# A change to a kernel

A Trainium2 kernel in raw Bass. Each change is traced through the code before it is run; then its result is given, and at the end why.

## The kernel

This version passes the check below. Parts that the changes do not touch are left out, as marked.

~~~python
import itertools
from contextlib import ExitStack, contextmanager
import concourse.bass as bass
import numpy as np
from concourse import mybir
F32 = mybir.dt.float32
I32 = mybir.dt.int32
U32 = mybir.dt.uint32
ALU = mybir.AluOpType
ACT = mybir.ActivationFunctionType
AX = mybir.AxisListType
P = 128
T = 1024
D = 256
KB = D // P
NT = T // P
SEQ = 64
SEQS = T // SEQ
LOADED = 16
CREDIT = 2
# ... lines 21 to 23 left out
EXPERTS = 8
TILES = 2 * T // P + EXPERTS - 1
PEER_KEYS = 64
PEER_TOP = 8
PEER_EXPERTS = 512
LAYERS = 8
class Chain:
    def __init__(self, eng, sem, passed):
        self.eng, self.sem, self.passed, self.base, self.n = eng, sem, passed, 0, 0
    def step(self, ins):
        ins.then_inc(self.sem, 1)
        self.n += 1
        self.eng.wait_ge(self.sem, self.base + self.n)
# ... lines 37 to 39 left out
    def wait(self):
        self.eng.wait_ge(self.sem, self.base + self.n)
# ... lines 42 to 44 left out
    def apart(self):
        self.eng.sem_inc(self.passed, 1)
# ... lines 47 to 53 left out
        self.base, self.n = start + trips * per, 0
class Core:
    def __init__(self, nc, ctx, dram):
        self.nc, self.ctx, self.dram = nc, ctx, dram
# ... lines 58 to 62 left out
    def sem(self, name):
        return self.ctx.enter_context(self.nc.semaphore(name))
    def give_back(self, sems, count):
        self.spare += [(s, count) for s in sems]
# ... lines 67 to 69 left out
    def count_masks(self, n):
        self.masks_made += n
        return self.masks_made - n
# ... lines 73 to 78 left out
        self.buf, self.width, self.at = buf, width, 0
# ... lines 80 to 91 left out
def bc(ap, axis, n):
    shape = list(ap.shape)
    return ap.unsqueeze(axis).broadcast_to(shape[:axis] + [n] + shape[axis:])
def shared(nc, ctx, dram):
    k = Core(nc, ctx, dram)
    k.X = k.sb("X", [P, NT, D])
    k.CTXT = k.sb("CTXT", [P, KB, T])
    k.XNT = k.sb("XNT", [P, KB, T])
    k.xs = [k.sb(f"xs{p}", [P, D]) for p in (0, 1)]
    k.xT = [k.sb(f"xT{p}", [P, KB, P]) for p in (0, 1)]
# ... lines 102 to 105 left out
    k.ident = k.sb("ident", [P, P])
    k.ones = k.sb("ones", [P, P])
# ... lines 108 to 112 left out
    k.zeros = k.sb("zeros", [P, P])
    k.half = k.sb("half", [P, 1])
# ... lines 115 to 119 left out
    k.bank = k.ctx.enter_context(nc.psum_tensor("bank", [P, 8, 512], F32))
    k.big = k.sb("big", [P, 38200])
    k.arena_buf, k.early, k.late = k.big[:, 0:16200], k.big[:, 16200:29400], k.big[:, 29400:38200]
    k.sh_g, k.sh_u, k.sh_d = k.sb("shared_g", [P, KB, 352]), k.sb("shared_u", [P, KB, 352]), k.sb("shared_d", [P, 3, D])
    k.gates = k.sb("gates", [P, 2, KB, EXPERTS])
# ... lines 125 to 130 stand in the diff
    k.passed = k.sem("passed")
    k.ln_var = k.sem("ln_var")
    k.ln_rstd = k.sem("ln_rstd")
    k.ln_out = k.sem("ln_out")
    k.xt_ps = k.sem("xt_ps")
    k.xt_sb = k.sem("xt_sb")
    k.CONST = 12
    return k
def constants(k):
    def pool(e):
        e.memset(k.ident[:, :], 0.0).then_inc(k.const, 1)
        e.memset(k.ones[:, :], 1.0).then_inc(k.const, 1)
# ... lines 143 to 148 left out
        e.memset(k.half[:, :], -0.5).then_inc(k.const, 1)
        e.memset(k.zeros[:, :], 0.0).then_inc(k.const, 1)
# ... lines 151 to 153 left out
        e.affine_select(out=k.ident[:, :], in_=k.ident[:, :], compare_op=ALU.not_equal, fill=1.0,
                        base=0, pattern=[[-1, P]], channel_multiplier=1).then_inc(k.const, 1)
        e.affine_select(out=k.tri[:, :], in_=k.tri[:, :], compare_op=ALU.is_ge, fill=0.0,
                        base=-1, pattern=[[1, P]], channel_multiplier=-1).then_inc(k.const, 1)
        e.affine_select(out=k.lower[:, :, :], in_=k.lower[:, :, :], compare_op=ALU.is_ge, fill=0.0,
                        base=-1, pattern=[[1, EXPERTS], [-1, EXPERTS]], channel_multiplier=0)\
# ... lines 160 to 165 left out
        e.affine_select(out=k.strips[:, 0], in_=k.strips[:, 0], compare_op=ALU.is_ge, fill=0.0, base=0,
                        pattern=[[-32, 4], [-8, 4]], channel_multiplier=1)
        e.affine_select(out=k.strips[:, 1], in_=k.strips[:, 1], compare_op=ALU.not_equal, fill=1.0, base=0,
                        pattern=[[-32, 4], [-1, 4]], channel_multiplier=1)
        e.affine_select(out=k.col8[:, :, :], in_=k.col8[:, :, :], compare_op=ALU.is_ge, fill=0.0, base=0,
                        pattern=[[-8, 4], [1, 32]], channel_multiplier=0).then_inc(k.strip_ok, 1)
        e.wait_ge(k.strip_ok, 2)
        e.affine_select(out=k.strips[:, 0], in_=k.strips[:, 0], compare_op=ALU.is_ge, fill=0.0, base=7,
# ... lines 174 to 184 stand in the diff
        e.wait_ge(k.const, k.CONST)
        e.wait_ge(k.strip_ok, 3)
        e.tensor_reduce(k.strip8[:, :], k.strips[:, 0].rearrange("p r j -> p j r"), AX.X, ALU.add)
        e.tensor_reduce(k.strip1[:, :], k.strips[:, 1].rearrange("p r j -> p j r"), AX.X, ALU.add)\
# ... lines 189 to 191 left out
def ln_stats_dve(e, k, ch, t, p):
    ch.step_fixed(e.bn_stats(k.st[p][:, :], k.X[:, t, :]))
    ch.step(e.bn_aggr(k.mv[p][:, :], k.st[p][:, :]))
    e.tensor_scalar(k.ve[p][:, :], k.mv[p][:, 1:2], LN_EPS, None, ALU.add).then_inc(k.ln_var, 1)
def ln_rstd_pool(e, k, at, p):
    e.wait_ge(k.ln_var, at + 1)
    e.tensor_tensor(k.rstd[p][:, :], k.ve[p][:, :], k.half[:, :], ALU.pow).then_inc(k.ln_rstd, 1)
def ln_norm_dve(e, k, at, t, p):
    e.wait_ge(k.ln_rstd, at + 1)
    e.wait_ge(k.xt_ps, at + 1)
    return e.tensor_scalar(k.xs[p][:, :], k.X[:, t, :], k.mv[p][:, 0:1], k.rstd[p][:, 0:1],
                           ALU.subtract, ALU.mult)
def ln_pair_dve(e, k, ch, at0, i):
    for p in (0, 1):
        ln_stats_dve(e, k, ch, i * 2 + p, p)
    for p in (0, 1):
        ln_norm_dve(e, k, i * 2 + (at0 + p), i * 2 + p, p).then_inc(k.ln_out, 1)
def pairs_ahead(ch, per, normalise, body):
    for i in range(NT // 2 - 1):
        body(i, lambda: normalise(i + 1))
    body(NT // 2 - 1, lambda: None)
def ln_tiles_dve(e, k, ch, at0, free=None, then=None):
# ... lines 214 to 216 left out
    def body(i, ahead):
        for p in (0, 1):
            if free:
                free(i, p)
            ln_norm_dve(e, k, i * 2 + (at0 + p), i * 2 + p, p).then_inc(k.ln_out, 1)
        ahead()
        if then:
            for p in (0, 1):
                then(i, p)
    stats(0)
    pairs_ahead(ch, 4, stats, body)
def ln_turn_pe(e, k, at, p, b):
    e.wait_ge(k.ln_out, at + 1)
    e.wait_ge(k.xt_sb, at + 1)
    for kb in range(KB):
        ins = e.transpose(k.bank[:, b, kb * P:(kb + 1) * P], k.xs[p][:, kb * P:(kb + 1) * P],
                          k.ident[:, :])
    ins.then_inc(k.xt_ps, 1)
def ln_copy_act(e, k, at, dst, b):
    e.wait_ge(k.xt_ps, at + 1 + CREDIT)
    e.copy(dst, k.bank[:, b, 0:D].rearrange("p (k m) -> p k m", k=KB)).then_inc(k.xt_sb, 1)
def qdq_dve(e, ch, src, dst, s3):
    am, s, rs = s3[:, 0:1], s3[:, 1:2], s3[:, 2:3]
    ch.step(e.tensor_reduce(am, src, AX.X, ALU.max, apply_absolute_value=True))
    ch.step(e.tensor_scalar(s, am, 1.0 / 127.0, 1e-8, ALU.mult, ALU.max))
    ch.step(e.reciprocal(rs, s))
    ch.step(e.tensor_scalar(dst, src, rs, 127.0, ALU.mult, ALU.min))
    ch.step(e.tensor_scalar(dst, dst, -127.0, ROUND, ALU.max, ALU.add))
    return e.tensor_scalar(dst, dst, ROUND, s, ALU.subtract, ALU.mult)
QDQ_STEPS = 5
def mm(e, out, pairs, start=True, stop=True):
    for n, (a, b) in enumerate(pairs):
        ins = e.matmul(out, a, b, start=start and n == 0, stop=stop and n == len(pairs) - 1)
# ... lines 250 to 461 stand in the diff
    a = ra.rearrange("p (g i j) -> p g i j", i=n, j=n)[:, 0:groups]
    b = rb.rearrange("p (g i j) -> p g i j", i=n, j=n)[:, 0:groups]
    ch.mark(e.tensor_tensor(a, bc(s, 2, n), bc(s, 3, n), ALU.is_gt))
    ch.step(e.tensor_tensor(b, bc(s, 2, n), bc(s, 3, n), ALU.is_equal))
    ch.step(e.tensor_tensor(b, b, bc(k.lower[:, 0:n, 0:n], 1, groups), ALU.mult))
# ... lines 467 to 473 left out
def experts(k, l, F, chunk, row, base, shared_expert, prefix):
    E = EXPERTS
    NC = F // chunk
# ... lines 477 to 482 left out
    at0, done0 = 8 * l, LOADED + 8 * l
# ... lines 484 to 489 left out
    A = Arena(k.big[:, low:3384], 3384 - low)
# ... lines 491 to 495 left out
    pos, pt, pr = [A.take(2, NT) for _ in range(3)]
# ... lines 497 to 501 left out
    A = Arena(k.big[:, low:3384], 3384 - low)
# ... lines 503 to 506 left out
        A = Arena(k.big[:, 3384:16200], 16200 - 3384)
# ... lines 508 to 522 left out
        S = {n: k.sem("m_" + n) for n in MOE_SEMS}
        k.moe, k.moe_at = S, {n: 0 for n in MOE_SEMS}
    S, start = k.moe, dict(k.moe_at)
# ... lines 526 to 533 left out
    if shared_expert:
        GU, HT, Y, XT = (4, 5), (6, 7), (0, 1), (2, 3)
    else:
        GU, HT, Y, XT = (0, 0), (4, 4), (6, 6), (7, 7)
# ... lines 538 to 540 left out
    def tell(ins, name, n=1):
        return ins.then_inc(S[name], n)
    def sp(e):
# ... lines 544 to 552 left out
        for x, d in order:
            if d:
                e.wait_ge(k.x_tile, LOADED + 8 * min(d, l))
# ... lines 556 to 559 left out
        for t in range(NT):
            e.wait_ge(k.ln_out, at0 + t + 1)
# ... lines 562 to 585 left out
    def dve(e):
        ch = k.chain(e, "dve")
# ... lines 588 to 599 left out
        tell(e.tensor_tensor(LG, lg, bc(mxr, 2, E), ALU.subtract), "mx")
# ... lines 601 to 671 left out
        def turned(s):
            after(e, "ht_ps", s + 1)
            tell(e.tensor_copy(hT[s % 2][:, 4:NB], k.bank[:, HT[0] + 1, 0:(NB - 4) * P]
                               .rearrange("p (b m) -> p b m", m=P)), "ht_dve")
        def result(s):
            after(e, "y_ps", s + 1)
            if s >= YS:
                after(e, f"y_st{s % YS}", 16 * (s // YS))
            tell(e.tensor_copy(ys[s % YS], k.bank[:, Y[s % 2], 0:D]), "y_sb")
# ... lines 681 to 694 left out
    def act(e):
        for t in range(NT):
            e.wait_ge(k.xt_ps, at0 + t + 1 + CREDIT)
            dst = k.XNT[:, :, t * P:(t + 1) * P] if shared_expert else k.xT[t % 2][:, :, :]
# ... lines 699 to 713 left out
        def rows(s):
            after(e, "xgt_ps", s + 1)
            if s >= 2:
                after(e, "gu_ps", s - 1)
            tell(e.copy(xgT[s % 2], k.bank[:, XT[s % 2], 0:D].rearrange("p (k m) -> p k m", k=KB)), "xgt_sb")
# ... lines 719 to 725 left out
        def turned(s):
            after(e, "ht_ps", s + 1)
            if s >= 1 + LAG:
                after(e, "y_ps", s - LAG)
            n = min(NB, 4)
            tell(e.copy(hT[s % 2][0:row, 0:n], k.bank[0:row, HT[s % 2], 0:n * P].rearrange("p (b m) -> p b m", m=P)),
                 "ht_act")
# ... lines 733 to 751 left out
        bank = k.bank
# ... lines 753 to 807 left out
        at = {}
        def turn(s):
            after(e, f"xg{s % RING}", 16 * (s // RING + 1))
            if s >= 2 or (s >= 1 and not LAG):
                after(e, "xgt_sb", s - LAG)
            for kb in range(KB):
                ins = e.transpose(bank[:, XT[s % 2], kb * P:(kb + 1) * P], xg[:, s % RING, kb * P:(kb + 1) * P], k.ident[:, :])
            tell(ins, "xgt_ps")
# ... lines 816 to 864 left out
    return dict(sp=sp, pool=pool, dve=dve, act=act, pe=pe)
def attention_wide(k, l):
    H, HD = 16, 128
    HALF = T // 2
    at0, done0 = 8 * l, LOADED + 8 * l
    A = Arena(k.arena_buf, 16200)
    W = Arena(k.late, 8800)
    w3 = [W.take(3, KB, HD) for _ in (0, 1)]
    wo = [W.take(D) for _ in (0, 1)]
    qT = [A.take(T) for _ in (0, 1)]
    kT = [A.take(T) for _ in (0, 1)]
# ... lines 876 to 878 left out
    pT = A.take(NT, P)
    cT = A.take(T)
    mx, sm, ri = A.take(NT), A.take(NT), A.take(NT)
    S = {n: k.sem("a2_" + n) for n in
         ("w0", "w1", "o0", "o1", "s_ps", "d_sb", "p_sb", "pb", "qk_ps", "qk_sb", "v_ps", "v_sb", "pt_ps",
          "pt_act", "pt_dve", "wo_ps", "wo_sb", "c_ps", "c_sb")}
    wsem, osem = [S["w0"], S["w1"]], [S["o0"], S["o1"]]
    g = k.dram
    masks0 = k.count_masks(1)
# ... lines 888 to 914 left out
        ch = k.chain(e, "dve")
# ... lines 916 to 926 left out
            e.tensor_tensor(s_sb, s, bc(mx, 2, SEQ), ALU.subtract).then_inc(S["d_sb"], 1)
# ... lines 928 to 998 left out
        bank = k.bank
# ... lines 1000 to 1015 left out
        def scores(h, p):
            e.wait_ge(S["qk_sb"], h * 4 + (4 + 2))
            for t in range(NT):
                for b in (0, 1):
                    c = slice((2 * t + b) * SEQ, (2 * t + b + 1) * SEQ)
                    ins = e.matmul(bank[b * SEQ:(b + 1) * SEQ, SB_, t * SEQ:(t + 1) * SEQ], qT[p][:, c], kT[p][:, c],
                                   start=True, stop=True)
            ins.then_inc(S["s_ps"], 1)
# ... lines 1024 to 1029 left out
        def out_proj(h, p, half, last=False):
# ... lines 1031 to 1049 left out
        def head(h, p, half, first=False, last=False):
# ... lines 1051 to 1062 left out
        head(0, 0, 0, first=True)
# ... lines 1064 to 1068 left out
    return dict(sp=sp, pool=pool, dve=dve, act=act, pe=pe)
class Stages:
    def __init__(self, sem, *names):
        self.sem, self.names = sem, names
# ... lines 1073 to 1080 left out
def lora_mixture(k, l):
    E, R = EXPERTS, 16
    at0, done0 = 8 * l, LOADED + 8 * l
    A = Arena(k.arena_buf, 16200)
    W = Arena(k.late[:, 2100:4100], 2000)
# ... lines 1086 to 1088 left out
    bias, gb = W.take(D), W.take(E)
# ... lines 1090 to 1096 left out
    tmp = [A.take(D) for _ in (0, 1)]
# ... lines 1098 to 1103 left out
        for dst, src in ((ga, g["l3_ga"]), (wt, g["l3_w"]), (lb, g["l3_b"]),
                         (bias, g["l3_bias"].partition_broadcast(P)), (gb, g["l3_gb"].partition_broadcast(P))):
# ... lines 1106 to 1111 left out
        ch = k.chain(e, "dve")
# ... lines 1113 to 1147 left out
        bank = k.bank
# ... lines 1149 to 1163 left out
    return dict(sp=sp, pool=pool, dve=dve, act=act, pe=pe)
def retention(k, l):
    H, HD = 2, 128
    at0, done0 = 8 * l, LOADED + 8 * l
    A = Arena(k.arena_buf, 16200)
    W = Arena(k.late[:, 4100:6900], 2800)
# ... lines 1170 to 1176 left out
    V, WR = A.take(NT, D), A.take(NT, D)
# ... lines 1178 to 1182 left out
    masks0 = k.count_masks(1)
# ... lines 1184 to 1187 left out
    one = k.sem("r4_scores")
# ... lines 1189 to 1195 left out
        for dst, src in ((wh, g["r4_wh"]), (wg, g["r4_wg"]), (wo, g["r4_wo"]), (dn, g["r4_decay"]),
                         (gam, g["r4_gamma"].partition_broadcast(P)), (bet, g["r4_beta"].partition_broadcast(P))):
# ... lines 1198 to 1212 left out
        ch = k.chain(e, "dve")
# ... lines 1214 to 1266 left out
        bank = k.bank
        e.wait_ge(ld, 16 * 6)
        S = bank[:, SB_, 0:H * SEQ]
# ... lines 1270 to 1321 left out
    return dict(sp=sp, pool=pool, dve=dve, act=act, pe=pe)
# ... lines 1323 to 1329 left out
def feature_attention(k, l):
    G = 8
    J = 4
    R = 32
    RG = P // R
# ... lines 1335 to 1342 left out
    at0, done0 = 8 * l, LOADED + 8 * l
    masks0 = k.count_masks(10)
    A, B = Arena(k.big[:, 3384:16200], 16200 - 3384), Arena(k.late, 8800)
# ... lines 1346 to 1354 left out
    rec, tmp = A.take(D), A.take(D)
    names = ("ld", "cm", "xm", "cv", "s_ps", "mx", "nt_ps", "nm", "t_ps", "ex", "v_ps", "vs", "o_ps", "od", "v_sb")
    S, start = k.again(names)
# ... lines 1358 to 1368 left out
        def keys(t):
            if t >= 2:
                after(e, "s_ps", STEPS * UNITS * (t - 1))
            e.tensor_tensor(cm[t % 2], bc(cr[:, t], 1, J), bc(k.strip8[:, :], 2, D), ALU.mult).then_inc(S["cm"], 1)
        def queries(t):
            e.wait_ge(k.ln_out, at0 + t + 1)
            if t >= 2:
                after(e, "t_ps", 2 * UNITS * (t - 1))
            e.tensor_tensor(xm[t % 2], bc(k.xs[t % 2][:, :], 1, J), bc(k.strip8[:, :], 2, D), ALU.mult)\
                .then_inc(S["xm"], 1)
        def places(p):
            return cv[p].rearrange("p k (h j) c -> p (k h) j c", j=2)
        def values(t):
            if t >= 2:
                after(e, "v_ps", UNITS * (t - 1))
            for kb in range(KB):
                src = k.CTXT[:, kb, t * P:(t + 1) * P].rearrange("p (h j c) -> p h j c", j=2, c=G)
                for j in (0, 1):
                    ins = e.tensor_copy(places(t % 2)[:, kb * G:(kb + 1) * G, j, 2 * G * j:2 * G * j + G], src[:, :, j])
            ins.then_inc(S["cv"], 1)
# ... lines 1389 to 1409 left out
        ch = k.chain(e, "dve")
# ... lines 1411 to 1427 left out
            e.tensor_tensor(tmp, od[:, 0:D], rec, ALU.mult).then_inc(S["v_sb"], 1)
# ... lines 1429 to 1456 left out
        def maxima(t):
            after(e, "nt_ps", t + 1)
            if t >= 2:
                after(e, "t_ps", 2 * UNITS * (t - 1))
            e.copy(nT[t % 2], k.bank[:, NTB, 0:D]).then_inc(S["nm"], 1)
        def exps(u):
            for n, pair in enumerate((B_, A_)):
                after(e, "t_ps", 2 * u + n + 1)
                if u >= 2 and n == 0:
                    after(e, "v_ps", u - 1)
                r = slice(strips(pair)[0], strips(pair)[1] + 1)
                e.activation(pt[u % 2][:, r].rearrange("p r j n -> p r (j n)"), k.bank[:, r, :], ACT.Exp,
                             scale=float(G) ** -0.5).then_inc(S["ex"], 1)
# ... lines 1470 to 1492 left out
        bank = k.bank
# ... lines 1494 to 1586 left out
    return dict(sp=sp, pool=pool, dve=dve, act=act, pe=pe)
def peer_mlp(k, l):
    I = 1024
    K, TOP, NE = PEER_KEYS, PEER_TOP, PEER_EXPERTS
# ... lines 1591 to 1594 left out
    at0, done0 = 8 * l, LOADED + 8 * l
    A = Arena(k.arena_buf, 16200)
    W = Arena(k.early, 13200)
    wq = W.take(KB, P)
    keys = W.take(2, K)
# ... lines 1600 to 1602 left out
    qT = A.take(T)
# ... lines 1604 to 1612 left out
    sm, ri = [[A.take(1) for _ in (0, 1)] for _ in range(2)]
# ... lines 1614 to 1617 left out
    wp = [A.take(NE) for _ in (0, 1)]
# ... lines 1619 to 1623 left out
    S = {n: k.sem("p7_" + n) for n in names}
    g = k.dram
    masks0 = k.count_masks(2)
    OUT = 7
    def rows(j, h):
        return g["out"].rearrange("(j p h) d -> j h p d", p=P, h=2)[bass.ds(j, 1), h].rearrange("j p d -> p (j d)")
    def sp(e):
        e.wait_ge(k.x_tile, LOADED + 8 * min(l, 6))
        for dst, src in ((wq, g["p7_q"]), (keys, g["p7_keys"]), (wgu, g["p7_gu"]), (de, g["p7_de"]),
                         (ue, g["p7_ue"]), (dn, g["p7_dn"])):
# ... lines 1634 to 1645 left out
    def pool(e):
        e.iota(iota64, pattern=[[1, TOP * TOP]], base=0, channel_multiplier=0, allow_small_or_imprecise_dtypes=True)\
            .then_inc(k.masks, 1)
        e.iota(iota512, pattern=[[1, NE]], base=0, channel_multiplier=0, allow_small_or_imprecise_dtypes=True)\
# ... lines 1650 to 1654 left out
        def tile_x(u, p, first=False):
# ... lines 1656 to 1659 left out
            else:
                src = k.XNT[:, :, bass.ds((u - p) * P, 2 * P)].rearrange("p k (m h) -> p k m h", h=2)[:, :, :, p]
            e.tensor_copy(xt[p], src).then_inc(S["xt"], 1)
        ch = Chain(e, S["wp"], k.passed)
# ... lines 1664 to 1684 left out
    def dve(e):
        ch = k.chain(e, "dve")
# ... lines 1687 to 1737 left out
        def turned(u, p, c):
            e.wait_ge(S["t_ps"], u * 3 + (c + 1))
            e.tensor_copy(hT[p][:, c], k.bank[:, 5 + c % 2, :].rearrange("p (b m) -> p b m", m=P))\
                .then_inc(S["t_dve"], 1)
# ... lines 1742 to 1773 left out
    def act(e):
# ... lines 1775 to 1787 left out
        def turned(u, p):
            e.wait_ge(S["t_ps"], u * 3 + 2)
            e.copy(hT[p][:, 1], k.bank[:, 6, :].rearrange("p (b m) -> p b m", m=P)).then_inc(S["t_act"], 1)
# ... lines 1791 to 1807 left out
    def pe(e):
        bank = k.bank
# ... lines 1810 to 1814 left out
        for n in (0, 1):
            mm(e, bank[:, n, :], [(wq[:, kb], k.XNT[:, kb, 512 * n:512 * n + 512]) for kb in range(KB)])\
                .then_inc(S["q_ps"], 1)
        e.wait_ge(S["q_sb"], 2)
        for u in range(NT):
# ... lines 1820 to 1824 left out
            if u >= NT - 2:
                ins.then_inc(S["q_ps"], 1)
# ... lines 1827 to 1839 left out
        def turn(u, p, c, first=False):
# ... lines 1841 to 1852 left out
        def down(u, p, first=False):
            e.wait_ge(S["t_act"], u + 1)
            e.wait_ge(S["t_dve"], u * 2 + 2)
            if not first:
                e.wait_ge(k.x_tile, u + done0)
            mm(e, bank[:, OUT, 0:D], [(hT[p][:, b // 4, b % 4], dn[:, b] if b < IB else ue[:, b - IB])
                                      for b in range(IB + EB)]).then_inc(S["o_ps"], 1)
# ... lines 1860 to 1873 left out
    return dict(sp=sp, pool=pool, dve=dve, act=act, pe=pe, stores=True)
# ... lines 1875 to 1884 left out
def later_layers(a, rows, cols):
# ... lines 1886 to 1913 left out
    sel = np.zeros((2, 2, 4, 2, 2, 8, 4, 2, 2, 8), np.float32)
    for part, jp, r, j, c in itertools.product(range(2), range(2), range(4), range(2), range(8)):
        sel[part, jp, r, j, part, c, r, jp, j, c] = 1.0
    ind = np.tile(np.eye(4, dtype=np.float32), (8, 1)).reshape(8, 4, 4)
    ind = np.concatenate([ind[0:1], np.zeros((7, 4, 4), np.float32)]).reshape(32, 4)
    ind = np.repeat(np.tile(ind, (4, 1))[:, :, None], P, axis=2)
    g["f6_tables"] = np.concatenate([sel.reshape(4, P, P).transpose(1, 0, 2), ind], axis=1)
    return g
def program(nc, dram, out, which=range(LAYERS)):
    with ExitStack() as ctx:
        dram = dict(dram, xn=nc.dram_tensor("xn", (T, D), F32, kind="Internal").ap(),
                    yg=nc.dram_tensor("yg", (TILES * P, D), F32, kind="Internal").ap(),
                    xd=nc.dram_tensor("xd", (T, D), F32, kind="Internal").ap(), out=out)
        k = shared(nc, ctx, dram)
        stages = [constants(k)] + [MAKERS[l](k, n) for n, l in enumerate(which)]
        out_st = k.sem("out_st")
# ... lines 1930 to 1943 stand in the diff
            e.wait_ge(k.x_tile, LOADED + 8 * (len(stages) - 1))
            e.dma_start(out.rearrange("(t p) d -> p t d", p=P), k.X[:, :, :]).then_inc(out_st, 16)
# ... lines 1946 to 1958 left out
def laid_out(a):
    def rows(w):
        return w.reshape(-1, P, w.shape[1]).transpose(1, 0, 2)
    def cols(v):
        return v.reshape(-1, P).T
    ctx = a["ctx_2048"].reshape(T, D)
    g = dict(x=a["x"].reshape(T, D), ctx=ctx, ctxT=rows(ctx.T))
# ... lines 1966 to 1972 stand in the diff
    import concourse.bacc as bacc
    from concourse.bass_utils import run_bass_kernel_spmd
    a = {n: np.asarray(v) for n, v in inputs.items()}
    nc = bacc.Bacc("TRN2", target_bir_lowering=False, num_devices=1)
    arrays, dram = {}, {}
    for name, v in laid_out(a).items():
        arrays[name] = np.ascontiguousarray(v)
        dram[name] = nc.dram_tensor(name, v.shape, mybir.dt.from_np(v.dtype), kind="ExternalInput").ap()
# ... lines 1981 to 1984 left out
~~~

## The check

Each version is built for the chip and then run in the instruction-level simulator with its race detector on. The run must end, and the outputs must be finite and agree with the reference within bounds. A version can fail by a data race, a semaphore race, a deadlock, NaN or inf, wrong values, a read of memory that it has not written, or a refusal by the build. The simulator fills memory that was never written with NaN and refuses most reads of bytes that still belong to an earlier tile.

## Change 1, to the kernel above

~~~diff
--- before.py
+++ after.py
@@ -125,6 +125,7 @@
     k.bias0 = k.sb("bias0", [P, D + 4])
     k.moe, k.moe_at = None, None
     k.x_tile = k.sem("x_tile")
+    k.x_first = k.sem("x_first")
     k.ctx_ld = k.sem("ctx_ld")
     k.const = k.sem("const")
     k.masks = k.sem("masks")
@@ -174,11 +175,9 @@
                         pattern=[[32, 4], [8, 4]], channel_multiplier=-1)
         e.affine_select(out=k.col8[:, :, :], in_=k.col8[:, :, :], compare_op=ALU.is_ge, fill=0.0, base=7,
                         pattern=[[8, 4], [-1, 32]], channel_multiplier=0).then_inc(k.strip_ok, 1)
-        e.wait_ge(k.ctx_ld, 16)
     def pe(e):
         e.sem_inc(k.xt_ps, CREDIT)
         e.wait_ge(k.const, k.CONST)
-        e.wait_ge(k.ctx_ld, 16)
     def act(e):
         e.sem_inc(k.xt_sb, CREDIT)
     def dve(e):
@@ -250,212 +249,325 @@
     return ins
 def attention_qdq(k, l):
     H, HD = 16, 16
-    HB = P // HD
+    HP, RG, R = H // 2, 4, 32
     at0 = 8 * l
     done0 = LOADED + 8 * l
     A = Arena(k.arena_buf, 16200)
-    W = Arena(k.early, 13200)
+    W = Arena(k.early, 3472)
     wn = [W.take(KB, D) for _ in range(2)]
     wT = [W.take(KB, D) for _ in range(2)]
     wk, wv = W.take(KB, D), W.take(KB, D)
-    bv, bp, bqk = W.take(D), k.bias0[:, 0:D], k.bias0[:, D:D + 4]
-    mask = A.take(HB, SEQ)
-    kbd = [A.take(KB, 2, HB, SEQ) for _ in (0, 1)]
+    bv, bp, bqk = W.take(HP, 2, HD), k.bias0[:, 0:D], k.bias0[:, D:D + 4]
+    head = A.take(RG * 2)
+    odd, bkm = A.take(2), A.take(KB, 2)
+    kbd = [A.take(KB, 2, 2, SEQ) for _ in (0, 1)]
     qT = [A.take(KB, P) for _ in (0, 1)]
-    kT = [A.take(KB, P) for _ in (0, 1)]
-    cd = [A.take(KB, 2, 2, SEQ) for _ in (0, 1)]
-    vbd = [A.take(2, H // 2, 2, HD) for _ in (0, 1)]
-    pr = [A.take(H, SEQ) for _ in (0, 1)]
-    pT = [A.take(H // 2, P) for _ in (0, 1)]
+    vbd = [A.take(2, HP, 2, HD + 1) for _ in (0, 1)]
+    pr = [A.take(RG, KB * 2, SEQ) for _ in (0, 1)]
+    pT = [A.take(HP, P) for _ in (0, 1)]
     oT = [A.take(KB, P) for _ in (0, 1)]
-    mx = [A.take(H) for _ in (0, 1)]
-    sm = [A.take(H) for _ in (0, 1)]
-    ri = [A.take(H) for _ in (0, 1)]
+    mx, ri = [A.take(H) for _ in (0, 1)], [A.take(H) for _ in (0, 1)]
     os = [A.take(D) for _ in (0, 1)]
-    tmp = [A.take(D) for _ in (0, 1)]
     s3 = [A.take(3) for _ in range(4)]
-    S = {n: k.sem("a0_" + n) for n in
-         ("w_ld", "w_dq", "w_ps", "w_sb", "cd", "qk_ps", "v_ps", "q_sb", "k_sb", "v_sb", "kbd",
-          "s_ps", "d_sb", "p_sb", "pt_ps", "pt_act", "pt_dve", "o_ps", "o_sb", "ot_ps", "ot_sb", "y_ps")}
-    k.give_back([S[n] for n in ("cd", "qk_ps", "q_sb", "k_sb", "v_sb", "kbd", "s_ps", "d_sb", "p_sb", "pt_ps",
-                                "pt_act", "pt_dve", "o_ps", "o_sb", "ot_ps", "ot_sb", "y_ps")], NT)
+    per_tile = ("k_ps", "q_ps", "k_sb", "q_sb", "v_ps", "v_cp", "v_sb", "s_ps", "d_sb", "o_ps", "o_sb", "ot_ps",
+                "ot_sb", "y_ps", "x_pre")
+    S = {n: k.sem("a0_" + n) for n in per_tile + ("wq_ld", "wk_ld", "wp_ld", "w_dq", "w_ps", "w_sb", "hd", "p_sb",
+                                                 "pt_ps", "pt_sb")}
+    k.give_back([S[n] for n in per_tile], NT)
     g = k.dram
-    masks0 = k.count_masks(5)
+    masks0 = k.count_masks(11)
+    TO, K, SC, V, O = 0, 1, 2, 6, 7
+    def half(c):
+        return slice(c * SEQ, (c + 1) * SEQ)
     def sp(e):
-        for dst, src in ((wn[0], g["wq"]), (wn[1], g["wp"]), (wk, g["wkT"]), (wv, g["wvT"]),
-                         (bqk, g["bqk"]), (bv, g["bv"].partition_broadcast(P)),
+        e.dma_start(wn[0], g["wq"]).then_inc(S["wq_ld"], 16)
+        e.dma_start(bqk, g["bqk"]).then_inc(S["wk_ld"], 16)
+        e.dma_start(wk, g["wkT"]).then_inc(S["wk_ld"], 16)
+        e.dma_start(k.CTXT[:, :, :], g["ctxT"]).then_inc(k.ctx_ld, 16)
+        e.dma_start(wv, g["wvT"]).then_inc(S["wk_ld"], 16)
+        for dst, src in ((wn[1], g["wp"]), (bv, g["bv"]),
                          (bp, g["bp"].partition_broadcast(P))):
-            e.dma_start(dst, src).then_inc(S["w_ld"], 16)
+            e.dma_start(dst, src).then_inc(S["wp_ld"], 16)
     def pool(e):
-        e.memset(mask, 1.0).then_inc(k.masks, 1)
+        ln_rstd_pool(e, k, at0, 0)
+        ln_rstd_pool(e, k, at0 + 1, 1)
+        e.memset(head, 1.0).then_inc(k.masks, 1)
+        e.memset(vbd[0], 0.0).then_inc(k.masks, 1)
+        e.memset(vbd[1], 0.0).then_inc(k.masks, 1)
+        e.wait_ge(k.masks, masks0 + 3)
+        e.affine_select(out=head, in_=head, compare_op=ALU.is_ge, fill=0.0, base=0,
+                        pattern=[[-HD, RG * 2]], channel_multiplier=1).then_inc(k.masks, 1)
+        e.wait_ge(k.masks, masks0 + 4)
+        e.affine_select(out=head, in_=head, compare_op=ALU.is_ge, fill=0.0, base=HD - 1,
+                        pattern=[[HD, RG * 2]], channel_multiplier=-1).then_inc(k.masks, 1)
+        ones = [vbd[p].rearrange("p b h c d -> p (b h) c d")[:, :, :, HD] for p in (0, 1)]
+        e.memset(ones[0], 1.0).then_inc(k.masks, 1)
+        e.memset(ones[1], 1.0).then_inc(k.masks, 1)
+        e.wait_ge(k.masks, masks0 + 7)
         for p in (0, 1):
-            e.memset(vbd[p], 0.0).then_inc(k.masks, 1)
-        e.wait_ge(k.masks, masks0 + 3)
-        e.affine_select(out=mask, in_=mask, compare_op=ALU.is_ge, fill=0.0, base=0,
-                        pattern=[[-HD, HB], [0, SEQ]], channel_multiplier=1).then_inc(k.masks, 1)
-        e.wait_ge(k.masks, masks0 + 4)
-        e.affine_select(out=mask, in_=mask, compare_op=ALU.is_ge, fill=0.0, base=HD - 1,
-                        pattern=[[HD, HB], [0, SEQ]], channel_multiplier=-1).then_inc(k.masks, 1)
-        e.wait_ge(k.masks, masks0 + 5)
-        for i in range(NT // 2):
-            for p in (0, 1):
-                ln_rstd_pool(e, k, i * 2 + (at0 + p), p)
-            for p in (0, 1):
-                t = i * 2 + p
-                e.wait_ge(S["v_ps"], i * 2 + (p + 1))
-                for kb in range(KB):
-                    ins = e.tensor_copy(
-                        cd[p][:, kb], bc(k.CTXT[:, kb, bass.ds(t * P, P)]
-                                         .rearrange("p (b m) -> p b m", b=2), 2, 2))
-                ins.then_inc(S["cd"], 1)
-            for p in (0, 1):
-                e.wait_ge(S["k_sb"], i * 2 + (p + 1))
-                for kb in range(KB):
-                    for b in (0, 1):
-                        ins = e.tensor_tensor(kbd[p][:, kb, b], bc(kT[p][:, kb, b * SEQ:(b + 1) * SEQ], 1, HB),
-                                              mask, ALU.mult)
-                ins.then_inc(S["kbd"], 1)
+            e.affine_select(out=ones[p], in_=ones[p], compare_op=ALU.is_ge, fill=0.0, base=0,
+                            pattern=[[0, H], [-SEQ, 2]], channel_multiplier=1).then_inc(k.masks, 1)
+        e.wait_ge(k.masks, masks0 + 9)
+        for p in (0, 1):
+            e.affine_select(out=ones[p], in_=ones[p], compare_op=ALU.is_ge, fill=0.0, base=SEQ - 1,
+                            pattern=[[0, H], [SEQ, 2]], channel_multiplier=-1).then_inc(k.masks, 1)
+        def value_bias(t):
+            e.wait_ge(S["v_cp"], t + 1)
+            e.wait_ge(S["wp_ld"], 48)
+            for b in (0, 1):
+                v = vbd[t % 2][:, b, :, :, 0:HD]
+                ins = e.tensor_tensor(v, v, bv, ALU.add)
+            ins.then_inc(S["v_sb"], 1)
+        def bias(t):
+            e.wait_ge(k.ln_out, at0 + t + 1)
+            e.tensor_tensor(k.X[:, t, :], k.X[:, t, :], bp, ALU.add).then_inc(S["x_pre"], 1)
+        value_bias(0)
+        ln_rstd_pool(e, k, at0 + 2, 0)
+        bias(0)
+        bias(1)
+        for i in range(NT):
+            if i + 1 < NT:
+                value_bias(i + 1)
+            if i + 2 < NT:
+                bias(i + 2)
+            if i + 3 < NT:
+                ln_rstd_pool(e, k, at0 + i + 3, (i + 3) % 2)
     def dve(e):
         ch = k.chain(e, "dve")
-        def normalise(i):
-            for p in (0, 1):
-                ln_stats_dve(e, k, ch, i * 2 + p, p)
-            for p in (0, 1):
-                ch.step(ln_norm_dve(e, k, i * 2 + (at0 + p), i * 2 + p, p))
-                qdq_dve(e, ch, k.xs[p][:, :], k.xs[p][:, :], s3[p]).then_inc(k.ln_out, 1)
-        e.wait_ge(k.x_tile, done0)
-        normalise(0)
-        e.wait_ge(S["w_ld"], 16 * 7)
-        for w in (0, 1):
+        def normalise(t):
+            p = t % 2
+            ch.step(ln_norm_dve(e, k, at0 + t, t, p))
+            qdq_dve(e, ch, k.xs[p][:, :], k.xs[p][:, :], s3[p]).then_inc(k.ln_out, 1)
+        def weights(w):
             for ob in range(KB):
                 qdq_dve(e, ch, wn[w][:, ob], wn[w][:, ob], s3[2 + ob]).then_inc(S["w_dq"], 1)
-        def body(i, ahead):
-            for p in (0, 1):
-                e.wait_ge(S["v_ps"], i * 2 + (p + 1 + CREDIT))
-                for half in (0, 1):
-                    r = slice(64 * half, 64 * half + 64)
-                    ins = e.tensor_tensor(
-                        vbd[p][r, :, :, half, :],
-                        k.bank[r, 4 * p, :].rearrange("p (b h o d) -> p b h o d", b=2, o=2, d=HD)[:, :, :, half],
-                        bc(bv[r, :].rearrange("p (h o d) -> p h o d", o=2, d=HD)[:, :, half], 1, 2),
-                        ALU.add)
-                ins.then_inc(S["v_sb"], 1)
-            for p in (0, 1):
-                e.wait_ge(S["s_ps"], i * 2 + (p + 1))
-                s = k.bank[:, 4 * p + 2:4 * p + 4, :].rearrange("p b (h m) -> p (b h) m", m=SEQ)
-                ch.step(e.tensor_reduce(mx[p], s, AX.X, ALU.max))
-                e.tensor_tensor(pr[p], s, bc(mx[p], 2, SEQ), ALU.subtract).then_inc(S["d_sb"], 1)
-            for p in (0, 1):
-                e.wait_ge(S["p_sb"], i * 2 + (p + 1))
-                ch.step(e.tensor_reduce(sm[p], pr[p], AX.X, ALU.add))
-                e.reciprocal(ri[p], sm[p])
-            for p in (0, 1):
-                e.wait_ge(S["pt_ps"], i * 2 + (p + 1))
-                e.tensor_copy(pT[p][:, 4:8], k.bank[:, 4 * p + 3, :].rearrange("p (h m) -> p h m", m=P))\
-                    .then_inc(S["pt_dve"], 1)
-            ahead()
-            for p in (0, 1):
-                e.wait_ge(S["o_ps"], i * 2 + (p + 1))
-                ch.step(e.tensor_tensor(os[p].rearrange("p (h d) -> p h d", d=HD),
-                                        k.bank[:, 4 * p, 0:D].rearrange("p (h d) -> p h d", d=HD),
-                                        bc(ri[p], 2, HD), ALU.mult))
-                qdq_dve(e, ch, os[p], os[p], s3[p]).then_inc(S["o_sb"], 1)
-            for p in (0, 1):
-                t = i * 2 + p
-                e.wait_ge(S["y_ps"], i * 2 + (p + 1))
-                ch.step(e.tensor_tensor(tmp[p], k.bank[:, 4 * p, 0:D], bp, ALU.add))
-                e.tensor_tensor(k.X[:, t, :], k.X[:, t, :], tmp[p], ALU.add).then_inc(k.x_tile, 1)
-        pairs_ahead(ch, 2 * (2 + (1 + QDQ_STEPS) + 1 + 1 + (1 + QDQ_STEPS) + 1), normalise, body)
+        def maxima(t):
+            p = t % 2
+            e.wait_ge(S["s_ps"], t + 1)
+            s = k.bank[:, SC:SC + RG, 0:4 * SEQ].rearrange("p r (h m) -> p r h m", m=SEQ)
+            m = mx[p].rearrange("p (r h) -> p r h", r=RG)
+            ch.step(e.tensor_reduce(m, s, AX.X, ALU.max))
+            e.tensor_tensor(pr[p], s, bc(m, 3, SEQ), ALU.subtract).then_inc(S["d_sb"], 1)
+        def outputs(t):
+            p = t % 2
+            e.wait_ge(S["o_ps"], t + 1)
+            o = k.bank[:, O, 0:H * (HD + 1)].rearrange("p (h d) -> p h d", d=HD + 1)
+            ch.step(e.reciprocal(ri[p], o[:, :, HD]))
+            ch.step(e.tensor_tensor(os[p].rearrange("p (h d) -> p h d", d=HD), o[:, :, 0:HD], bc(ri[p], 2, HD),
+                                    ALU.mult))
+            qdq_dve(e, ch, os[p], os[p], s3[2 + p]).then_inc(S["o_sb"], 1)
+        def result(t):
+            e.wait_ge(S["y_ps"], t + 1)
+            e.wait_ge(S["x_pre"], t + 1)
+            e.tensor_tensor(k.X[:, t, :], k.X[:, t, :], k.bank[:, V, D:2 * D], ALU.add).then_inc(k.x_tile, 1)
+        e.wait_ge(k.x_first, 16)
+        ln_stats_dve(e, k, ch, 0, 0)
+        ln_stats_dve(e, k, ch, 1, 1)
+        e.wait_ge(S["wq_ld"], 16)
+        weights(0)
+        normalise(0)
+        e.wait_ge(k.masks, masks0 + 5)
+        ch.step(e.tensor_reduce(odd, head.rearrange("p (r j) -> p j r", j=2), AX.X, ALU.add))
+        e.wait_ge(S["wk_ld"], 48)
+        e.tensor_tensor(bkm, bc(odd, 1, KB), bc(bqk[:, 2:4], 2, 2), ALU.mult).then_inc(S["hd"], 1)
+        normalise(1)
+        e.wait_ge(k.x_tile, done0)
+        ln_stats_dve(e, k, ch, 2, 0)
+        for i in range(NT):
+            maxima(i)
+            if i == 0:
+                e.wait_ge(S["wp_ld"], 48)
+                weights(1)
+            if i > 0:
+                outputs(i - 1)
+            if i + 2 < NT:
+                normalise(i + 2)
+            if i > 0:
+                result(i - 1)
+            if i + 3 < NT:
+                ln_stats_dve(e, k, ch, i + 3, (i + 3) % 2)
+        outputs(NT - 1)
+        result(NT - 1)
     def act(e):
-        for w in (0, 1):
+        def weights(w, b):
             e.wait_ge(S["w_ps"], w + 1)
-            e.copy(wT[w], k.bank[:, w, :].rearrange("p (k m) -> p k m", k=KB)).then_inc(S["w_sb"], 1)
-        for i in range(NT // 2):
-            for p in (0, 1):
-                ln_copy_act(e, k, i * 2 + (at0 + p), k.xT[p][:, :, :], 4 * p)
-            for p in (0, 1):
-                e.wait_ge(S["qk_ps"], i * 2 + (p + 1))
-                for dst, n, sem in ((kT[p], 2, "k_sb"), (qT[p], 0, "q_sb")):
-                    for ob in range(KB):
-                        ins = e.activation(dst[:, ob], k.bank[:, 4 * p + 1, (n + ob) * P:(n + ob + 1) * P],
-                                           ACT.Identity, bias=bqk[:, n + ob:n + ob + 1])
-                    ins.then_inc(S[sem], 1)
-            for p in (0, 1):
-                e.wait_ge(S["d_sb"], i * 2 + (p + 1))
-                e.activation(pr[p], pr[p], ACT.Exp, scale=float(HD) ** -0.5).then_inc(S["p_sb"], 1)
-            for p in (0, 1):
-                e.wait_ge(S["pt_ps"], i * 2 + (p + 1))
-                e.copy(pT[p][:, 0:4], k.bank[:, 4 * p + 2, :].rearrange("p (h m) -> p h m", m=P))\
-                    .then_inc(S["pt_act"], 1)
-            for p in (0, 1):
-                e.wait_ge(S["ot_ps"], i * 2 + (p + 1))
-                e.copy(oT[p], k.bank[:, 4 * p + 1, 0:D].rearrange("p (k m) -> p k m", k=KB))\
-                    .then_inc(S["ot_sb"], 1)
+            e.copy(wT[w], k.bank[:, b, :].rearrange("p (k m) -> p k m", k=KB)).then_inc(S["w_sb"], 1)
+        def rows(t):
+            ln_copy_act(e, k, at0 + t, k.xT[t % 2][:, :, :], TO)
+        def keys(t):
+            e.wait_ge(S["k_ps"], t + 1)
+            if t == 0:
+                e.wait_ge(S["hd"], 1)
+            if t >= 2:
+                e.wait_ge(S["s_ps"], t - 1)
+            for kb in range(KB):
+                for j in (0, 1):
+                    ins = e.activation(kbd[t % 2][:, kb, :, j, :],
+                                       k.bank[:, K, kb * P:(kb + 1) * P].rearrange("p (b m) -> p b m", b=2),
+                                       ACT.Identity, bias=bkm[:, kb, j:j + 1], scale=odd[:, j:j + 1])
+            ins.then_inc(S["k_sb"], 1)
+        def queries(t):
+            e.wait_ge(S["q_ps"], t + 1)
+            for kb in range(KB):
+                ins = e.activation(qT[t % 2][:, kb], k.bank[:, TO, (2 + kb) * P:(3 + kb) * P], ACT.Identity,
+                                   bias=bqk[:, kb:kb + 1])
+            ins.then_inc(S["q_sb"], 1)
+        def exps(t):
+            e.wait_ge(S["d_sb"], t + 1)
+            for r in (0, 2):
+                e.activation(pr[t % 2][:, r:r + 2], pr[t % 2][:, r:r + 2], ACT.Exp, scale=float(HD) ** -0.5)\
+                    .then_inc(S["p_sb"], 1)
+        def turned(t):
+            for n in (0, 1):
+                e.wait_ge(S["pt_ps"], 2 * t + n + 1)
+                e.copy(pT[t % 2][:, 4 * n:4 * n + 4], k.bank[:, SC + n, :].rearrange("p (h m) -> p h m", m=P))\
+                    .then_inc(S["pt_sb"], 1)
+        def values(t):
+            e.wait_ge(S["v_ps"], t + 1)
+            e.wait_ge(k.masks, masks0 + 11)
+            if t >= 2:
+                e.wait_ge(S["o_ps"], t - 1)
+            for c in (0, 1):
+                ins = e.copy(vbd[t % 2][half(c), :, :, c, 0:HD],
+                             k.bank[half(c), V, 0:D].rearrange("p (b h d) -> p b h d", b=2, d=HD))
+            ins.then_inc(S["v_cp"], 1)
+        def out_rows(t):
+            e.wait_ge(S["ot_ps"], t + 1)
+            e.copy(oT[t % 2], k.bank[:, TO, 0:D].rearrange("p (k m) -> p k m", k=KB)).then_inc(S["ot_sb"], 1)
+        weights(0, O)
+        rows(0)
+        keys(0)
+        queries(0)
+        values(0)
+        for i in range(NT):
+            if i + 1 < NT:
+                rows(i + 1)
+                keys(i + 1)
+            exps(i)
+            if i + 1 < NT:
+                queries(i + 1)
+            turned(i)
+            if i + 1 < NT:
+                values(i + 1)
+            if i == 0:
+                weights(1, O)
+            if i > 0:
+                out_rows(i - 1)
+        out_rows(NT - 1)
     def pe(e):
         bank = k.bank
-        e.sem_inc(S["v_ps"], CREDIT)
-        for w in (0, 1):
+        def weights(w, b):
             e.wait_ge(S["w_dq"], 2 * w + 2)
             for ob in range(KB):
                 for kb in range(KB):
-                    ins = e.transpose(bank[:, w, kb * D + ob * P:kb * D + (ob + 1) * P],
+                    ins = e.transpose(bank[:, b, kb * D + ob * P:kb * D + (ob + 1) * P],
                                       wn[w][:, ob, kb * P:(kb + 1) * P], k.ident[:, :])
             ins.then_inc(S["w_ps"], 1)
-        e.wait_ge(S["w_sb"], 2)
-        for i in range(NT // 2):
-            for p in (0, 1):
-                e.wait_ge(k.x_tile, i * 2 + (done0 + p - 1))
-                ln_turn_pe(e, k, i * 2 + (at0 + p), p, 4 * p)
-            for p in (0, 1):
-                t = i * 2 + p
-                e.wait_ge(k.xt_sb, i * 2 + (at0 + p + 1 + CREDIT))
-                for ob in range(KB):
-                    o = slice(ob * P, (ob + 1) * P)
-                    mm(e, bank[:, 4 * p + 1, ob * P:(ob + 1) * P],
-                       [(wT[0][:, kb, o], k.xT[p][:, kb, :]) for kb in range(KB)])
-                    ins = mm(e, bank[:, 4 * p + 1, (2 + ob) * P:(3 + ob) * P],
-                             [(wk[:, kb, o], k.CTXT[:, kb, bass.ds(t * P, P)]) for kb in range(KB)])
-                ins.then_inc(S["qk_ps"], 1)
-                e.wait_ge(S["cd"], i * 2 + (p + 1))
+        def turn(t):
+            e.wait_ge(k.ln_out, at0 + t + 1)
+            if t >= 3:
+                e.wait_ge(S["ot_sb"], t - 2)
+            for kb in range(KB):
+                ins = e.transpose(bank[:, TO, kb * P:(kb + 1) * P], k.xs[t % 2][:, kb * P:(kb + 1) * P], k.ident[:, :])
+            ins.then_inc(k.xt_ps, 1)
+        def keys(t):
+            if t > 0:
+                e.wait_ge(S["k_sb"], t)
+            for ob in range(KB):
+                ins = mm(e, bank[:, K, ob * P:(ob + 1) * P],
+                         [(wk[:, kb, ob * P:(ob + 1) * P], k.CTXT[:, kb, t * P:(t + 1) * P]) for kb in range(KB)])
+            ins.then_inc(S["k_ps"], 1)
+        def queries(t):
+            e.wait_ge(k.xt_sb, at0 + t + 1 + CREDIT)
+            for ob in range(KB):
+                ins = mm(e, bank[:, TO, (2 + ob) * P:(3 + ob) * P],
+                         [(wT[0][:, kb, ob * P:(ob + 1) * P], k.xT[t % 2][:, kb, :]) for kb in range(KB)])
+            ins.then_inc(S["q_ps"], 1)
+        def values(t):
+            if t >= 3:
+                e.wait_ge(k.x_tile, done0 + t - 2)
+            if t >= 1:
+                e.wait_ge(S["v_cp"], t)
+            for b in (0, 1):
+                for kb in range(KB):
+                    for c in (0, 1):
+                        ins = e.matmul(bank[half(c), V, b * P:(b + 1) * P],
+                                       k.CTXT[:, kb, t * P + b * SEQ:t * P + (b + 1) * SEQ],
+                                       wv[:, kb, c * P:(c + 1) * P], start=kb == 0, stop=kb == KB - 1)
+            ins.then_inc(S["v_ps"], 1)
+        def scores(t):
+            e.wait_ge(S["k_sb"], t + 1)
+            e.wait_ge(S["q_sb"], t + 1)
+            if t > 0:
+                e.wait_ge(S["pt_sb"], 2 * t)
+            for kb in range(KB):
                 for b in (0, 1):
-                    ins = mm(e, bank[:, 4 * p, b * D:(b + 1) * D],
-                             [(cd[p][:, kb, b].rearrange("p c m -> p (c m)"), wv[:, kb]) for kb in range(KB)])
-                ins.then_inc(S["v_ps"], 1)
-            for p in (0, 1):
-                e.wait_ge(S["q_sb"], i * 2 + (p + 1))
-                e.wait_ge(S["kbd"], i * 2 + (p + 1))
-                for kb in range(KB):
-                    for b in (0, 1):
-                        r = slice(b * SEQ, (b + 1) * SEQ)
-                        ins = e.matmul(bank[r, 4 * p + 2 + kb, :], qT[p][:, kb, r],
-                                       kbd[p][:, kb, b].rearrange("p h m -> p (h m)"), start=True, stop=True)
-                ins.then_inc(S["s_ps"], 1)
-            for p in (0, 1):
-                e.wait_ge(S["p_sb"], i * 2 + (p + 1))
-                for h2 in range(H // 2):
-                    ins = e.transpose(bank[:, 4 * p + 2 + h2 // 4, (h2 % 4) * P:(h2 % 4 + 1) * P],
-                                      pr[p][:, 2 * h2:2 * h2 + 2].rearrange("p h m -> p (h m)"), k.ident[:, :])
+                    for r in range(RG):
+                        q = slice(r * R, (r + 1) * R)
+                        ins = e.matmul(bank[half(b), SC + r, kb * P:(kb + 1) * P], qT[t % 2][q, kb, half(b)],
+                                       kbd[t % 2][q, kb, b].rearrange("p j m -> p (j m)"), start=True, stop=True)
+            ins.then_inc(S["s_ps"], 1)
+        def turned(t):
+            for n in (0, 1):
+                e.wait_ge(S["p_sb"], 2 * t + n + 1)
+                for i in range(4):
+                    ins = e.transpose(bank[:, SC + n, i * P:(i + 1) * P],
+                                      pr[t % 2][:, 2 * n + i // 2, 2 * (i % 2):2 * (i % 2) + 2]
+                                      .rearrange("p j m -> p (j m)"), k.ident[:, :])
                 ins.then_inc(S["pt_ps"], 1)
-            for p in (0, 1):
-                e.wait_ge(S["pt_act"], i * 2 + (p + 1))
-                e.wait_ge(S["pt_dve"], i * 2 + (p + 1))
-                e.wait_ge(S["v_sb"], i * 2 + (p + 1))
-                for h2 in range(H // 2):
-                    for b in (0, 1):
-                        r = slice(b * SEQ, (b + 1) * SEQ)
-                        ins = e.matmul(bank[r, 4 * p, h2 * 2 * HD:(h2 + 1) * 2 * HD], pT[p][:, h2, r],
-                                       vbd[p][:, b, h2].rearrange("p o d -> p (o d)"), start=True, stop=True)
-                ins.then_inc(S["o_ps"], 1)
-            for p in (0, 1):
-                e.wait_ge(S["o_sb"], i * 2 + (p + 1))
-                for kb in range(KB):
-                    ins = e.transpose(bank[:, 4 * p + 1, kb * P:(kb + 1) * P], os[p][:, kb * P:(kb + 1) * P],
-                                      k.ident[:, :])
-                ins.then_inc(S["ot_ps"], 1)
-            for p in (0, 1):
-                e.wait_ge(S["ot_sb"], i * 2 + (p + 1))
-                mm(e, bank[:, 4 * p, 0:D], [(oT[p][:, kb], wT[1][:, kb]) for kb in range(KB)])\
-                    .then_inc(S["y_ps"], 1)
+        def outputs(t):
+            e.wait_ge(S["pt_sb"], 2 * t + 2)
+            e.wait_ge(S["v_sb"], t + 1)
+            if t > 0:
+                e.wait_ge(S["o_sb"], t)
+            for i in range(HP):
+                h = 4 * (i % 2) + i // 2
+                for b in (0, 1):
+                    ins = e.matmul(bank[half(b), O, h * 2 * (HD + 1):(h + 1) * 2 * (HD + 1)], pT[t % 2][:, i, half(b)],
+                                   vbd[t % 2][:, b, h].rearrange("p c d -> p (c d)"), start=True, stop=True)
+            ins.then_inc(S["o_ps"], 1)
+        def out_rows(t):
+            e.wait_ge(S["o_sb"], t + 1)
+            e.wait_ge(S["q_sb"], min(t + 3, NT))
+            for kb in range(KB):
+                ins = e.transpose(bank[:, TO, kb * P:(kb + 1) * P], os[t % 2][:, kb * P:(kb + 1) * P], k.ident[:, :])
+            ins.then_inc(S["ot_ps"], 1)
+        def result(t):
+            e.wait_ge(S["ot_sb"], t + 1)
+            e.wait_ge(S["v_cp"], min(t + 2, NT))
+            if t == 0:
+                e.wait_ge(S["w_sb"], 2)
+            mm(e, bank[:, V, D:2 * D], [(oT[t % 2][:, kb], wT[1][:, kb]) for kb in range(KB)]).then_inc(S["y_ps"], 1)
+        e.wait_ge(S["wk_ld"], 48)
+        e.wait_ge(k.ctx_ld, 16)
+        keys(0)
+        weights(0, O)
+        e.wait_ge(S["w_sb"], 1)
+        turn(0)
+        queries(0)
+        values(0)
+        scores(0)
+        turn(1)
+        for i in range(NT):
+            if i + 1 < NT:
+                keys(i + 1)
+                queries(i + 1)
+                values(i + 1)
+            turned(i)
+            if i > 0:
+                out_rows(i - 1)
+            if i + 1 < NT:
+                scores(i + 1)
+            if i == 0:
+                weights(1, O)
+                e.wait_ge(S["w_sb"], 2)
+            if i > 0:
+                result(i - 1)
+            outputs(i)
+            if i + 2 < NT:
+                turn(i + 2)
+        out_rows(NT - 1)
+        result(NT - 1)
     return dict(sp=sp, pool=pool, dve=dve, act=act, pe=pe)
 def rank_dve(e, ch, k, mask, s, n, ra, rb):
     groups = s.shape[1]
@@ -1930,14 +2042,15 @@
         block = ctx.enter_context(nc.Block())
         def run(e, who):
             for n, s in enumerate(stages):
-                if n > 0 and who != "sp":
+                if n > 1 and who != "sp":
                     e.wait_ge(k.x_tile, LOADED + 8 * (n - 1))
                 if who in s:
                     s[who](e)
         @block.sync
         def _(e):
-            e.dma_start(k.X[:, :, :], dram["x"].rearrange("(t p) d -> p t d", p=P)).then_inc(k.x_tile, 16)
-            e.dma_start(k.CTXT[:, :, :], dram["ctxT"]).then_inc(k.ctx_ld, 16)
+            xr = dram["x"].rearrange("(t p) d -> p t d", p=P)
+            e.dma_start(k.X[:, 0:2, :], xr[:, 0:2]).then_inc(k.x_first, 16)
+            e.dma_start(k.X[:, 2:NT, :], xr[:, 2:NT]).then_inc(k.x_tile, 16)
             run(e, "sp")
             if "stores" in stages[-1]:
                 return
@@ -1966,7 +2079,11 @@
     g["wq"], g["wp"] = rows(a["L0_xattn_wq"]), rows(a["L0_xattn_wp"])
     g["wkT"], g["wvT"] = rows(a["L0_xattn_wkv"][:D].T), rows(a["L0_xattn_wkv"][D:].T)
     g["bqk"] = np.concatenate([cols(a["L0_xattn_bq"]), cols(a["L0_xattn_bkv"][:D])], axis=1)
-    g["bv"], g["bp"] = a["L0_xattn_bkv"][D:], a["L0_xattn_bp"]
+    spread = np.zeros((2, SEQ, 8, 2, 16), np.float32)
+    for c in (0, 1):
+        spread[c, :, :, c] = a["L0_xattn_bkv"][D:].reshape(8, 2, 16)[:, c]
+    by_half = np.arange(D).reshape(8, 2, 16).transpose(1, 0, 2).reshape(D)
+    g["wvT"], g["bv"], g["bp"] = g["wvT"][:, :, by_half], spread.reshape(P, 8, 2, 16), a["L0_xattn_bp"]
     g.update(later_layers(a, rows, cols))
     return g
 def kernel(**inputs):
~~~

### Trace

1. Hunks in diff order.
   - `shared` gains semaphore `x_first`.
   - `constants` loses `ctx_ld` waits on Pool and PE.
   - `attention_qdq` is rewritten. Banks are `TO, K, SC, V, O = 0, 1, 2, 6, 7`, with scores in 2 to 5. There are new tiles (`head`, `odd`, `bkm`, a 17-wide `vbd`), new semaphores, `masks` 5 to 11, and Pool adds both biases.
   - `run` waits on `x_tile` only for `n > 1`. X is loaded as tiles 0:2 on `x_first` and 2:8 on `x_tile`.
   - `laid_out` permutes `wvT` columns by half and spreads `bv` to [128,8,2,16].

2. Space. W holds 1024 + 1024 + 512 + 512 + 256 = 3328 of 3472. A holds about 7.8K of 16200 words. Both fit.

3. Does anything read X early? DVE waits `x_first` 16 before stats 0 and 1, and `x_tile` 16 before `ln_stats_dve(..., 2, 0)`. Pool's `bias(t)` waits `ln_out` t+1, which DVE posts after the wait that covers tile t. ACT and PE touch no X. DVE increments `x_tile` only after its own wait for 16, so PE's wait for 17 or more cannot be met by a partial load.

4. Loads. `wk_ld` carries `bqk`, `wk` and `wv`, and is waited at the full 48 by PE and DVE. ACT reads `bqk` after `hd` and `q_ps`, which follow those waits. `wp_ld` is waited at 48 by DVE and Pool. The Trainium skill warns that with two DMAs in flight on one semaphore the later one can fill a partial count, and every wait here is at the total. CTXT is now awaited by PE inside the layer; later layers sit behind `x_tile`, reached only through PE.

5. Masks. `head`, `vbd[0]` and `vbd[1]` make 3; two selects on `head` make 5; two memsets of ones make 7; the selects make 9 and 11. Each dependent step waits first. DVE waits 5 and ACT waits 11. Ones for c=0 survive on partitions 0-63, for c=1 on 64-127. `odd[:, j]` sums `head` over r, giving 16-row parity.

6. Arithmetic. For channel r*32 + j*16 of block kb the head is 8kb + 2r + j. `scores` puts it at bank 2+r, column kb*128 + j*64. `turned` puts (r=2n+i//2, kb=i%2) at `pT` slot 4n+i with partitions (j m). `outputs` picks `h = 4 * (i % 2) + i // 2`, which is 4kb + r, and vbd[b,h] has head 2h+c on half c. The `by_half` columns are (c,h,d), which matches `values`. `bv` is zero in the off half, so `value_bias` keeps the zero blocks. Column 16 sums the probabilities. 16*17 = 272 columns fit a bank, and `o[:, :, HD]` is the denominator.

7. PSUM rules. `scores` uses four 32-row tiles; the skill warns that two row tiles must not write one bank together, and here each r has its own bank SC+r. In `values`, the c groups interleave over kb with `start` in quadrants 0-1 against 2-3. The skill makes the zero region bank by quadrant, so they are independent, and b=1 starts after b=0 ends.

8. Bank TO. `queries(t)` waits `xt_sb`, so the ACT `rows` read is over. `out_rows(i-1)` waits `q_sb` i+2, so ACT `queries(i+1)` is over. `turn(i+2)` follows `scores(i+1)`, which waited `q_sb` i+2, and waits `ot_sb` i. `queries(i+1)` follows `result(i-2)`, which waited `ot_sb` i-1. All closed.

9. Bank V, the tightest. At i=1 PE issues `values(2)`, then `result(0)` waits only `v_cp` 2. Can ACT still be copying tile 2 from V while PE writes V D:2D? `result(0)` also waits `ot_sb` 1, and ACT issues `values(i + 1)` before `out_rows(i - 1)`. ACT is strict FIFO in the skill, so `ot_sb` 1 implies that copy finished. The same holds at i=4: `ot_sb` 4 follows `values(5)`.
   DVE reads: `values(3)` waits `x_tile` 17, so result 0 is read. On the last trips no `values` remains. `result(7)` follows `out_rows(7)`, which waits `o_sb` 8, and DVE issues `outputs(7)` after `result(6)`. `result(6)` follows `o_sb` 7, after DVE result 5. Closed by order on in-order engines plus a semaphore.

10. Banks K, SC and O. `keys(t)` waits `k_sb` t. `scores(t)` waits `pt_sb` 2t. `turned` waits `p_sb`, which follows DVE's whole read through `d_sb`; ACT reads bank 2 while PE writes bank 3. O: `weights(1, O)` is followed by `w_sb` 2 before `outputs(0)`; later `o_sb` t comes after both DVE reads.

11. SBUF reuse. `kbd` waits `s_ps` t-1; `vbd` waits `o_ps` t-1. `qT`, `pT`, `oT`, `os` and `xT` are rewritten after a PE count that follows their last reader in PE order. `ve[p]` is rewritten by `ln_stats(i+3)` after `normalise(i+1)` waited `ln_rstd`. `xs[p]` waits `xt_ps` t+1, which with the credit of 2 means transpose t-2 is done. X: `result` waits `x_pre`.

12. Deadlock, start. DVE stats feed Pool rstd 0 and 1, then masks reach 5, then `hd`. ACT `keys(0)` proceeds, and `values(0)` posts `v_cp` 1. Pool runs `value_bias(0)`, then rstd 2, needed by `normalise(2)` in DVE trip 0. PE `weights(1)` needs `w_dq` 4, which follows `maxima(0)`.
    Middle, i=3: `maxima(3)`, exps, `turned`; PE `out_rows(2)` needs `o_sb` 3 from DVE trip 3 and `q_sb` 5 from ACT after exps. `normalise(5)` needs rstd 5 from Pool trip 2, fed by stats in DVE trip 2. `result(2)` needs `x_pre` 3 from Pool trip 0. `turn(5)` needs `ln_out` 6 from that trip. No cycle.
    Last: the tails wait on counts of 8 that all arrive.

13. Counts afterwards. `ln_var`, `ln_rstd`, `ln_out`, `xt_ps` and `xt_sb` each gain 8. All fifteen `per_tile` semaphores end at NT, `x_pre` included (2 + 6), so `give_back` is truthful. It returns 15 where 17 were returned; `feature_attention` asks for exactly 15 names. The body of `again` and the semaphore total are left out.

14. Operands. Activation takes [P,1] `scale` and `bias`; Pool reads only SBUF; each DVE op has at most one PSUM input; `bv` and the `vbd` slices are both [128,8,2,16]. Shapes of `bkm`, `m` and the ones views agree.

15. Weighing. No fault was found. The riskiest access is `result` writing bank V beside ACT's `values` copy, closed by `e.wait_ge(S["ot_sb"], t + 1)` together with ACT's issue order. What remains is the unseen semaphore pool. The forecast is a pass.

Verdict before the run: it passes the check (chance of passing: 86 in 100).

### Result

The version passed the check. It also gave the right result on a Trainium2 chip.

## Why change 1 passed

A near version failed with a data race:

~~~text
RaceCondition: Serialization hazard (Pool instruction with Q7 core 4 writing SBUF partitions 64-79 then Pool instruction with Q7 core 0 writing SBUF partitions 64-79): the earlier instruction is Pool instruction #32 and engine Pool is only synchronized with Pool instructions through #31 when the current instruction issues; two Q7 cores both reading, or both writing, the same 16 SBUF partitions at the same time can corrupt data and hang the Pool engine (seen on trn2 hardware). Make the Pool engine wait for the earlier instruction's completion before it issues the current one.
Earlier instruction:
[cut]
~~~

From that version to this one (the hunks that bear on the fault; 6 others are left out):

~~~diff
--- before.py
+++ after.py
@@ -258,5 +258,5 @@
     wT = [W.take(KB, D) for _ in range(2)]
     wk, wv = W.take(KB, D), W.take(KB, D)
-    bv, bp, bqk = W.take(2, HP, HD), k.bias0[:, 0:D], k.bias0[:, D:D + 4]
+    bv, bp, bqk = W.take(HP, 2, HD), k.bias0[:, 0:D], k.bias0[:, D:D + 4]
     head = A.take(RG * 2)
     odd, bkm = A.take(2), A.take(KB, 2)
@@ -276,6 +276,6 @@
     k.give_back([S[n] for n in per_tile], NT)
     g = k.dram
-    masks0 = k.count_masks(6)
-    TO, QK, SC, V, O = 0, 1, 2, 6, 7
+    masks0 = k.count_masks(11)
+    TO, K, SC, V, O = 0, 1, 2, 6, 7
     def half(c):
         return slice(c * SEQ, (c + 1) * SEQ)
@@ -286,5 +286,5 @@
         e.dma_start(k.CTXT[:, :, :], g["ctxT"]).then_inc(k.ctx_ld, 16)
         e.dma_start(wv, g["wvT"]).then_inc(S["wk_ld"], 16)
-        for dst, src in ((wn[1], g["wp"]), (bv.rearrange("p c h d -> p (c h d)"), g["bv"].partition_broadcast(P)),
+        for dst, src in ((wn[1], g["wp"]), (bv, g["bv"]),
                          (bp, g["bp"].partition_broadcast(P))):
             e.dma_start(dst, src).then_inc(S["wp_ld"], 16)
@@ -301,14 +301,21 @@
         e.affine_select(out=head, in_=head, compare_op=ALU.is_ge, fill=0.0, base=HD - 1,
                         pattern=[[HD, RG * 2]], channel_multiplier=-1).then_inc(k.masks, 1)
+        ones = [vbd[p].rearrange("p b h c d -> p (b h) c d")[:, :, :, HD] for p in (0, 1)]
+        e.memset(ones[0], 1.0).then_inc(k.masks, 1)
+        e.memset(ones[1], 1.0).then_inc(k.masks, 1)
+        e.wait_ge(k.masks, masks0 + 7)
         for p in (0, 1):
-            for c in (0, 1):
-                ins = e.memset(vbd[p][half(c), :, :, c, HD:HD + 1], 1.0)
-        ins.then_inc(k.masks, 1)
+            e.affine_select(out=ones[p], in_=ones[p], compare_op=ALU.is_ge, fill=0.0, base=0,
+                            pattern=[[0, H], [-SEQ, 2]], channel_multiplier=1).then_inc(k.masks, 1)
+        e.wait_ge(k.masks, masks0 + 9)
+        for p in (0, 1):
+            e.affine_select(out=ones[p], in_=ones[p], compare_op=ALU.is_ge, fill=0.0, base=SEQ - 1,
+                            pattern=[[0, H], [SEQ, 2]], channel_multiplier=-1).then_inc(k.masks, 1)
         def value_bias(t):
             e.wait_ge(S["v_cp"], t + 1)
             e.wait_ge(S["wp_ld"], 48)
-            for c in (0, 1):
-                v = vbd[t % 2][half(c), :, :, c, 0:HD]
-                ins = e.tensor_tensor(v, v, bc(bv[half(c), c], 1, 2), ALU.add)
+            for b in (0, 1):
+                v = vbd[t % 2][:, b, :, :, 0:HD]
+                ins = e.tensor_tensor(v, v, bv, ALU.add)
             ins.then_inc(S["v_sb"], 1)
         def bias(t):
@@ -418,5 +425,5 @@
         def values(t):
             e.wait_ge(S["v_ps"], t + 1)
-            e.wait_ge(k.masks, masks0 + 6)
+            e.wait_ge(k.masks, masks0 + 11)
             if t >= 2:
                 e.wait_ge(S["o_ps"], t - 1)
@@ -2074,6 +2080,9 @@
     g["wkT"], g["wvT"] = rows(a["L0_xattn_wkv"][:D].T), rows(a["L0_xattn_wkv"][D:].T)
     g["bqk"] = np.concatenate([cols(a["L0_xattn_bq"]), cols(a["L0_xattn_bkv"][:D])], axis=1)
+    spread = np.zeros((2, SEQ, 8, 2, 16), np.float32)
+    for c in (0, 1):
+        spread[c, :, :, c] = a["L0_xattn_bkv"][D:].reshape(8, 2, 16)[:, c]
     by_half = np.arange(D).reshape(8, 2, 16).transpose(1, 0, 2).reshape(D)
-    g["wvT"], g["bv"], g["bp"] = g["wvT"][:, :, by_half], a["L0_xattn_bkv"][D:][by_half], a["L0_xattn_bp"]
+    g["wvT"], g["bv"], g["bp"] = g["wvT"][:, :, by_half], spread.reshape(P, 8, 2, 16), a["L0_xattn_bp"]
     g.update(later_layers(a, rows, cols))
     return g
~~~

The decisive rule is in the message: two Pool instructions may not have different Q7 cores both reading, or both writing, the same 16 SBUF partitions unless Pool waits between them. Cores are counted from the operand's start partition, so an instruction starting at 0 uses core 4 for partitions 64-79, while one starting at 64 uses core 0.

The near version set the ones with `e.memset(vbd[p][half(c), :, :, c, HD:HD + 1], 1.0)`. At c=1 it starts at partition 64. The last wait before it is for `masks0 + 4`, which leaves the second `affine_select` on `head` unawaited. That select, covering all partitions, is likely #32, with Pool synchronized through #31; the message does not name the pair. The bytes differ, and the shared partitions are enough. Its `value_bias` also used `half(c)` slices.

This version keeps every Pool operand in the layer at start 0 over 128 partitions. The ones are written by `e.memset(ones[0], 1.0)` and trimmed by `affine_select`. The bias uses `v = vbd[t % 2][:, b, :, :, 0:HD]` with a `bv` that the host spreads with zeros in the other half. Core k then always owns 16k to 16k+15, so the unawaited select is harmless. `masks0 + 7`, `masks0 + 9` and ACT's `masks0 + 11` order the same-byte rewrites. The version also ran correctly on a chip.

The trace in hindsight. The forecast was right. The pass rested on steps 8 to 12, whose bank, reuse and deadlock counts hold on recount; step 9's close by `ot_sb` with ACT's order is sound. The real near-miss was not tested: step 14 says of Pool that it "reads only SBUF", and step 5 counts the masks 3, 5, 7, 9, 11 correctly, but neither asks which Q7 core serves which partitions. Step 6 explains why `bv` is zero in the off half numerically, without seeing that this keeps the add at partition 0. Step 13 left the body of `again` and the semaphore total open because those lines are left out; the pass settles both for this build.

To carry over. When a change adds Pool instructions on partition slices, compare each operand's start partition with that of the Pool instructions not yet awaited: where their partitions overlap, different starts put different Q7 cores on the same partitions even where the bytes are disjoint.
